# A change to a kernel

A Trainium2 kernel in Tile for eight cores. Each change is traced through the code before it is run; then its result is given, and at the end why.

## The inputs

From the reference program:

~~~python
kernel_name = 'mk_xattn_ffn_d1_seqx_r4_1bff6b'
~~~

The reference program's inputs, by name, type and shape, before any split over the cores:

~~~text
x: bfloat16 [4, 512, 512]
ctx_2048: bfloat16 [4, 512, 512]
L0_xattn_Wq: bfloat16 [512, 512]
L0_xattn_Wk: bfloat16 [512, 512]
L0_xattn_Wv: bfloat16 [512, 512]
L0_ffn_Wr: bfloat16 [512, 7]
L0_ffn_br: bfloat16 [7]
L0_ffn_gate_bias: bfloat16 [7]
L0_ffn_Wup: bfloat16 [7, 512, 512]
L0_ffn_bup: bfloat16 [7, 512]
L0_ffn_Wgate: bfloat16 [7, 512, 512]
L0_ffn_bgate: bfloat16 [7, 512]
L0_ffn_Wdown: bfloat16 [7, 512, 512]
L0_ffn_bdown: bfloat16 [7, 512]
L0_ffn_Wsu: bfloat16 [512, 512]
L0_ffn_bsu: bfloat16 [512]
L0_ffn_Wsg: bfloat16 [512, 512]
L0_ffn_bsg: bfloat16 [512]
L0_ffn_Wsd: bfloat16 [512, 512]
L0_ffn_bsd: bfloat16 [512]
~~~

## The kernel

This version passes the check below. Lines that stand in the diff are not repeated here, as marked.

~~~python
import numpy as np
# ... lines 2 to 7 stand in the diff
AF = mybir.ActivationFunctionType
OP = mybir.AluOpType
AX = mybir.AxisListType
def input_shard_spec():
    return {
        "x": (("core_a", "core_b"), "hbm", None),
        "ctx_2048": (("core_a", "core_b"), None, None),
    }
def kernel(tc, ins, outs):
    nc = tc.nc
    P = 128
    NT = 2
    out = outs[0]
    x_in = ins["x"][0]
    ctx_in = ins["ctx_2048"][0]
    const_np = np.zeros((P, 522), np.float32)
    ar = np.arange(P)
    const_np[:, 0:P] = np.eye(P)
    const_np[ar, P + ar // 16] = 1.0
    const_np[:, 136] = (ar // 16) % 2 == 0
    const_np[:, 137] = (ar // 16) % 2 == 1
    const_np[:, 138:266] = ar[:, None] < ar[None, :]
    const_np[:, 266:394] = 1.0
    const_np[:, 394:522] = ar[None, :]
    const_d = nc.inline_tensor(const_np)
    import contextlib
    es = contextlib.ExitStack()
    with es:
        es.enter_context(tc.manual_schedule())
        cpool = es.enter_context(tc.sbuf_pool(name="const", bufs=1))
        wpool = es.enter_context(tc.sbuf_pool(name="w", bufs=1))
        work = es.enter_context(tc.sbuf_pool(name="work", bufs=2))
        psM = es.enter_context(tc.psum_pool(name="psM", bufs=2))
        ea = es.enter_context(contextlib.ExitStack())
        apool = ea.enter_context(tc.sbuf_pool(name="attn", bufs=1))
        awork = ea.enter_context(tc.sbuf_pool(name="awork", bufs=2))
        psS = ea.enter_context(tc.psum_pool(name="psS", bufs=1))
# ... lines 45 to 51 stand in the diff
        Wq, Wk, Wv = ins["L0_xattn_Wq"], ins["L0_xattn_Wk"], ins["L0_xattn_Wv"]
        nc.sync.dma_start_transpose(out=wk[0][:], in_=Wk[0:256, :])
        nc.sync.dma_start_transpose(out=ctxT[:], in_=ctx_in)
        nc.sync.dma_start_transpose(out=wq[0][:], in_=Wq[0:P, :])
        nc.sync.dma_start_transpose(out=wk[1][:], in_=Wk[256:512, :])
        nc.sync.dma_start_transpose(out=wq[1][:], in_=Wq[P:512, :])
        nc.sync.dma_start_transpose(out=wk[2][:], in_=Wv[0:256, :])
        nc.sync.dma_start_transpose(out=wk[3][:], in_=Wv[256:512, :])
        nc.scalar.preload_act_table_set("natural_log_exp_and_others")
        wu, wg, wd = [], [], []
        for e in range(8):
            ts = []
            for k, (nm, snm) in enumerate((("L0_ffn_Wup", "L0_ffn_Wsu"), ("L0_ffn_Wgate", "L0_ffn_Wsg"), ("L0_ffn_Wdown", "L0_ffn_Wsd"))):
                t = wpool.tile([P, 4, 512], BF, name=f"w{k}_{e}")
                src = ins[snm][:, :] if e == 0 else ins[nm][e - 1]
                nc.sync.dma_start(out=t[:], in_=src.rearrange("(t p) i -> p t i", p=P))
                ts.append(t)
            wu.append(ts[0]); wg.append(ts[1]); wd.append(ts[2])
        wr = cpool.tile([P, 4, 7], BF, name="wr")
        nc.gpsimd.dma_start(out=wr[:], in_=ins["L0_ffn_Wr"].rearrange("(t p) e -> p t e", p=P))
        brow = cpool.tile([16, 512], BF, name="brow")
        nc.gpsimd.dma_start(out=brow[0:1, :], in_=ins["L0_ffn_bsu"][None, :])
        nc.gpsimd.dma_start(out=brow[1:8, :], in_=ins["L0_ffn_bup"][:, :])
        nc.gpsimd.dma_start(out=brow[8:9, :], in_=ins["L0_ffn_bsg"][None, :])
        nc.gpsimd.dma_start(out=brow[9:16, :], in_=ins["L0_ffn_bgate"][:, :])
        bd = cpool.tile([8, 512], BF, name="bd")
        nc.gpsimd.dma_start(out=bd[7:8, :], in_=ins["L0_ffn_bsd"][None, :])
        nc.gpsimd.dma_start(out=bd[0:7, :], in_=ins["L0_ffn_bdown"][:, :])
# ... lines 80 to 89 stand in the diff
        nc.vector.memset(selw[:], 0.0)
        Vp = apool.tile([P, 4, 32, 17], BF, name="Vp")
        nc.gpsimd.memset(Vp[:, :, :, 16:17], 1.0)
        pw = psM.tile([P, 512], F32, name="pw", tag="M")
# ... lines 94 to 101 stand in the diff
        st = work.tile([P, NT, 6], F32, name="lnst")
        mv = work.tile([P, NT, 2], F32, name="lnmv")
        for t in range(NT):
# ... lines 105 to 110 stand in the diff
        build_selT(0, 1)
        build_selT(4, 5)
        xnT = apool.tile([P, 4, 256], BF, name="xnT")
        for t in range(NT):
            xn = awork.tile([P, 512], BF, name="xn", tag="xn")
            nc.vector.tensor_scalar(xn[:], xt[:, t, :], mv[:, t, 0:1], rs1[:, t:t + 1], op0=OP.subtract, op1=OP.mult)
# ... lines 117 to 171 stand in the diff
                for k in range(4):
                    nc.tensor.matmul(pvh[:, q * P:(q + 1) * P], ctxT[:, k, mt * P:(mt + 1) * P], wk[2 * half + q][:, k, 1:256:2], start=(k == 0), stop=(k == 3))
            nc.vector.tensor_copy(Vp[:, mt, half * 16:half * 16 + 16, 0:16], pvh[:].rearrange("p (h d) -> p h d", d=16))
        Sb = {}
        x2 = cpool.tile([P, NT, 512], F32, name="x2")
        x2T = [cpool.tile([P, 4, P], BF, name=f"x2T{t}") for t in range(NT)]
        xh = [cpool.tile([P, 512], BF, name=f"xh{t}") for t in range(NT)]
        order = [(0, 0), (1, 0), (0, 1), (1, 1), (0, 2), (0, 3), (1, 2), (1, 3)]
        steps = [(T, j, mt) for (T, j) in order for mt in range(4)]
        pps, exps, pvt = {}, {}, {}
        def emit_S(i):
            T, j, sub = steps[i]
            rp, mp = sub // 2, sub % 2
            Sb[i] = psS.tile([P, 2, 2, 256], F32, name="S", tag="S", bufs=2)
            for m2 in range(2):
                mt = 2 * mp + m2
                for b in range(2):
                    rg = 2 * rp + b
                    nc.tensor.matmul(Sb[i][:, b, m2, :], KT[j][32 * rg:32 * rg + 32, mt * P:(mt + 1) * P],
# ... lines 191 to 197 stand in the diff
                pvt[(T, j // 2)] = pv = psS.tile([P, 512], F32, name="pv", tag=f"pv{T}")
                nc.tensor.matmul(pv[:, 0:272], zer[:, 0:P], zer[:, 0:272], start=True, stop=False, skip_group_check=True)
            pv = pvt[(T, j // 2)]
            rp, mp = sub // 2, sub % 2
            for b in range(2):
                for par in range(2):
                    h = 8 * j + 2 * (2 * rp + b) + par
                    for m2 in range(2):
                        nc.tensor.matmul(pv[:, (h % 16) * 17:(h % 16) * 17 + 17], pps[i][:, b, m2, par * P:(par + 1) * P],
                                         Vp[:, 2 * mp + m2, h, :], start=False, stop=False, skip_group_check=True)
        st2 = [cpool.tile([P, 2, 6], F32, name=f"st2_{t}") for t in range(NT)]
        def post_half(T, half):
            pvv = pvt[(T, half)][:, 0:272].rearrange("p (h c) -> p h c", c=17)
            rz = work.tile([P, 16], F32, name="rz", tag="rz")
            nc.vector.reciprocal(rz[:], pvv[:, :, 16])
            at = work.tile([P, 256], F32, name="at", tag="at")
            nc.vector.tensor_tensor(at[:].rearrange("p (h d) -> p h d", d=16), pvv[:, :, 0:16], rz[:].unsqueeze(2).to_broadcast([P, 16, 16]), op=OP.mult)
            hs = slice(256 * half, 256 * half + 256)
            nc.vector.tensor_tensor(x2[:, T, hs], at[:], xt[:, T, hs], op=OP.add)
            nc.vector.bn_stats(st2[T][:, half, :], x2[:, T, hs])
        mv2, rs2, xl = {}, {}, {}
        def ln2_stat(T):
            mv2[T] = work.tile([P, 2], F32, name="mv2", tag="mv2")
            nc.vector.bn_aggr(mv2[T][:], st2[T][:].rearrange("p a b -> p (a b)"))
        def ln2_rstd(T):
# ... lines 223 to 232 stand in the diff
            pt = psM.tile([P, 4, P], BF, name="pt2", tag="M")
            for k in range(4):
# ... lines 235 to 268 stand in the diff
            nmx = work.tile([P, 1], F32, name="nmx", tag="nmx")
            nc.vector.tensor_reduce(nmx[:], gmt[T][:, 0:7], axis=AX.X, op=OP.max, negate=True)
            ex = work.tile([P, 8], F32, name="ex", tag="ex")
            se = work.tile([P, 1], F32, name="se", tag="se")
            nc.scalar.activation(ex[:, 0:7], gmt[T][:, 0:7], AF.Exp, bias=nmx[:], accum_out=se[:])
            rse = work.tile([P, 1], F32, name="rse", tag="rse")
            nc.vector.reciprocal(rse[:], se[:])
            prob[T] = cpool.tile([P, 8], F32, name=f"prob{T}")
            nc.gpsimd.memset(prob[T][:, 7:8], 1.0)
            nc.vector.tensor_scalar(prob[T][:, 0:7], ex[:, 0:7], rse[:], None, op0=OP.mult)
        OH = [cpool.tile([P, 7, P], BF, name=f"OH{t}") for t in range(NT)]
        posm = {}
        def positions(T):
            pp_ = psM.tile([P, 8], F32, name="ppos", tag="M")
            nc.tensor.matmul(pp_[:, 0:7], LT[:], mk[T][:], start=True, stop=(T == 0))
            if T == 1:
                nc.tensor.matmul(pp_[:, 0:7], ones[:], mk[0][:], start=False, stop=True)
            posm[T] = cpool.tile([P, 7], F32, name=f"posm{T}")
            nc.vector.tensor_tensor(posm[T][:], pp_[:, 0:7], pen2[T][:], op=OP.add)
# ... lines 288 to 332 stand in the diff
        iot = cpool.tile([P, P], BF, name="iot")
        bT = cpool.tile([P, 4, 16], F32, name="bT")
        def misc_consts():
            nc.vector.tensor_tensor(gbs[:], gb[:, 0, :], gb[:, 1, :], op=OP.add)
            nc.vector.tensor_copy(LT[:], cst[:, 138:266])
            nc.vector.tensor_copy(ones[:], cst[:, 266:394])
            nc.vector.tensor_copy(iot[:], cst[:, 394:522])
            ptb = psM.tile([P, 4, 16], BF, name="ptb", tag="M")
# ... lines 341 to 370 stand in the diff
            emit_exp(i)
            if i + 1 < n:
                emit_S(i + 1)
            if i >= 1:
                emit_PV(i - 1)
                if i - 1 == 11:
                    post_half(0, 0)
                if i - 1 == 15:
                    post_half(1, 0)
            for f in fill.get(i, []):
                f()
        emit_PV(n - 1)
# ... lines 383 to 422 stand in the diff
                for T in range(NT):
                    nc.tensor.matmul(pgx[:, k, :], xh[T][:, k * P:(k + 1) * P], OH[T][:, e - 1, :], start=(T == 0), stop=(T == 1))
# ... lines 425 to 439 stand in the diff
            ppt = psM.tile([8, P], BF, name="ppt", tag="M")
# ... lines 441 to 475 stand in the diff
~~~

## The check

Each version is built for the chip and then run in the instruction-level simulator with its race detector on. The run must end, and the outputs must be finite and agree with the reference within bounds. A version can fail by a data race, a semaphore race, a deadlock, NaN or inf, wrong values, a read of memory that it has not written, or a refusal by the build. The simulator fills memory that was never written with NaN and refuses most reads of bytes that still belong to an earlier tile. Tile gives a tile its slot at its first write; tiles of one tag take their slots in the order in which the code first writes them, while other ready work may be reordered; a deadlock over slots is found when the kernel is built.

## Change 1, to the kernel above

~~~diff
--- before.py
+++ after.py
@@ -2,6 +2,7 @@
 import concourse.bass as bass
 import concourse.tile as tile
 from concourse import mybir
+from concourse.libnrt import PhysicalAddress, get_dma_mask_from_physical, logical_to_physical_core_id
 BF = mybir.dt.bfloat16
 F32 = mybir.dt.float32
 I32 = mybir.dt.int32
@@ -45,7 +46,7 @@
         xt = cpool.tile([P, NT, 512], BF, name="xt")
         nc.sync.dma_start(out=xt[:], in_=x_in.rearrange("(t p) d -> p t d", p=P))
         cst = cpool.tile([P, 522], F32, name="cst")
-        nc.gpsimd.dma_start(out=cst[:], in_=const_d[:, :])
+        nc.scalar.dma_start(out=cst[:], in_=const_d[:, :])
         wq = [apool.tile([P, 4, P], BF, name="wq0"), apool.tile([P, 4, 384], BF, name="wq1")]
         wk = [apool.tile([P, 4, 256], BF, name=f"wk{i}") for i in range(4)]
         ctxT = apool.tile([P, 4, 512], BF, name="ctxT")
@@ -80,10 +81,9 @@
         gb = cpool.tile([P, 2, 7], BF, name="gb")
         nc.gpsimd.dma_start(out=gb[:, 0, :], in_=ins["L0_ffn_br"][None, :].to_broadcast([P, 7]))
         nc.gpsimd.dma_start(out=gb[:, 1, :], in_=ins["L0_ffn_gate_bias"][None, :].to_broadcast([P, 7]))
-        beps = cpool.tile([P, 3], F32, name="beps")
+        beps = cpool.tile([P, 2], F32, name="beps")
         nc.vector.memset(beps[:, 0:1], 1e-6)
         nc.vector.memset(beps[:, 1:2], 1e-5)
-        nc.vector.memset(beps[:, 2:3], -4.0)
         zer = cpool.tile([P, 512], BF, name="zer")
         nc.vector.memset(zer[:], 0.0)
         selw = cpool.tile([P, 184], BF, name="selw")
@@ -94,8 +94,6 @@
         for i in range(12):
             nc.tensor.matmul(pw[:], zer[:, 0:P], zer[:], start=True, stop=True)
         ident = cpool.tile([P, P], BF, name="ident")
-        nc.vector.tensor_copy(ident[:], cst[:, 0:P])
-        nc.vector.tensor_copy(selw[:, 56:64], cst[:, P:P + 8])
         selT = cpool.tile([P, 8, P], BF, name="selT")
         def build_selT(c0, c1):
             nc.vector.tensor_copy(selT[:, c0:c1, :].rearrange("p c (g i) -> p (c g) i", i=16), cst[:, 8 * c0:8 * c1].unsqueeze(2).to_broadcast([P, 8 * (c1 - c0), 16]))
@@ -105,6 +103,8 @@
             nc.vector.bn_stats(st[:, t, :], xt[:, t, :])
         for t in range(NT):
             nc.vector.bn_aggr(mv[:, t, :], st[:, t, :])
+        nc.vector.tensor_copy(ident[:], cst[:, 0:P])
+        nc.vector.tensor_copy(selw[:, 56:64], cst[:, P:P + 8])
         rs1 = work.tile([P, NT], F32, name="rs1")
         nc.scalar.activation(rs1[:], mv[:, :, 1], AF.Ln, bias=beps[:, 1:2])
         nc.scalar.activation(rs1[:], rs1[:], AF.Exp, scale=-0.5)
@@ -117,55 +117,83 @@
             pt = psM.tile([P, 4, P], BF, name="pt", tag="M")
             for k in range(4):
                 nc.tensor.transpose(pt[:, k, :], xn[:, k * P:(k + 1) * P], ident[:])
-            if t == 0:
-                nc.scalar.copy(xnT[:, :, t * P:(t + 1) * P], pt[:])
-            else:
-                nc.vector.tensor_copy(xnT[:, :, t * P:(t + 1) * P], pt[:])
+            nc.scalar.copy(xnT[:, :, t * P:(t + 1) * P], pt[:])
         KT = [apool.tile([P, 512], BF, name=f"KT{j}") for j in range(4)]
         Qm = [apool.tile([P, NT, 2, P], BF, name=f"Qm{j}") for j in range(4)]
         kr, qr, sk, sq = {}, {}, {}, {}
-        def k_raw(j, act=False):
-            pk = psM.tile([P, 512], F32, name="pk", tag="M")
-            for k in range(4):
-                nc.tensor.matmul(pk[:], wk[j][:, k, 0:256:2], ctxT[:, k, :], start=(k == 0), stop=(k == 3))
-            kr[j] = awork.tile([P, 512], BF, name="kr", tag="kr", bufs=3)
-            sk[j] = awork.tile([P, 512], BF, name="sk", tag="sk", bufs=2)
-            nc.vector.tensor_copy(kr[j][:], pk[:])
-            if act:
-                nc.scalar.activation(sk[j][:], pk[:], AF.Square)
-            else:
+        def scratch(name, n, pool_s=False):
+            if pool_s:
+                t = psS.tile([P, 2, 2, 256], F32, name=name, tag="S", bufs=2)
+                return t[:, 0, :, :].rearrange("p a b -> p (a b)")[:, 0:n]
+            t = psM.tile([P, n], F32, name=name, tag="M")
+            return t[:]
+        pks = {}
+        def k_raw(j, parts=(0, 1, 2, 3), s_bank=False):
+            if 0 in parts:
+                pks[j] = scratch("pk", 512, s_bank)
+            pk = pks[j]
+            for k in parts:
+                nc.tensor.matmul(pk, wk[j][:, k, 0:256:2], ctxT[:, k, :], start=(k == 0), stop=(k == 3))
+            if 3 in parts:
+                kr[j] = awork.tile([P, 512], BF, name="kr", tag="kr", bufs=3)
+                sk[j] = awork.tile([P, 512], BF, name="sk", tag="sk", bufs=2)
+                nc.vector.tensor_copy(kr[j][:], pk)
                 nc.vector.tensor_tensor(sk[j][:], kr[j][:], kr[j][:], op=OP.mult)
         def q_raw(j, act=False):
-            pq = psM.tile([P, 256], F32, name="pq", tag="M")
+            pq = scratch("pq", 256)
             for k in range(4):
                 lw = wq[0][:, k, :] if j == 0 else wq[1][:, k, (j - 1) * P:j * P]
-                nc.tensor.matmul(pq[:], lw, xnT[:, k, :], start=(k == 0), stop=(k == 3))
+                nc.tensor.matmul(pq, lw, xnT[:, k, :], start=(k == 0), stop=(k == 3))
             qr[j] = awork.tile([P, 256], BF, name="qr", tag="qr", bufs=3)
             sq[j] = awork.tile([P, 256], BF, name="sq", tag="sq", bufs=2)
-            nc.vector.tensor_copy(qr[j][:], pq[:])
             if act:
-                nc.scalar.activation(sq[j][:], pq[:], AF.Square)
+                nc.scalar.activation(sq[j][:], pq, AF.Square)
+                nc.scalar.copy(qr[j][:], pq)
             else:
+                nc.vector.tensor_copy(qr[j][:], pq)
                 nc.vector.tensor_tensor(sq[j][:], qr[j][:], qr[j][:], op=OP.mult)
-        def rs_group(js):
-            pss = psM.tile([P, 512], F32, name="pss", tag="M")
+        psss = {}
+        def ssq(key, js, first=True, last=True, s_bank=False):
+            if first:
+                psss[key] = scratch("pss", 512, s_bank)
+            pss = psss[key]
             for i, j in enumerate(js):
-                nc.tensor.matmul(pss[:], selw[:, 56 - 8 * j:184 - 8 * j], sk[j][:], start=(i == 0), stop=False)
-                nc.tensor.matmul(pss[:], selw[:, 24 - 8 * j:152 - 8 * j], sq[j][:].unsqueeze(1).to_broadcast([P, 2, 256]), start=False, stop=(i == len(js) - 1))
+                nc.tensor.matmul(pss, selw[:, 24 - 8 * j:152 - 8 * j], sq[j][:].unsqueeze(1).to_broadcast([P, 2, 256]), start=(first and i == 0), stop=False)
+                nc.tensor.matmul(pss, selw[:, 56 - 8 * j:184 - 8 * j], sk[j][:], start=False, stop=(last and i == len(js) - 1))
+        rsbs = {}
+        def rsq(key):
             rs = awork.tile([P, 512], F32, name="rs", tag="rs", bufs=1)
-            nc.scalar.activation(rs[:], pss[:], AF.Ln, scale=1.0 / 16, bias=beps[:, 0:1])
-            rsb = awork.tile([P, 512], BF, name="rsb", tag="rsb")
-            nc.scalar.activation(rsb[:], rs[:], AF.Exp, scale=-0.5)
-            return rsb
-        def scale_kq(j, rsb):
-            pr2 = psM.tile([P, 256], F32, name="pr2", tag="M")
-            nc.tensor.matmul(pr2[:], selT[:, 4 + j, :], rsb[:, 0:256], start=True, stop=True)
-            pr = psM.tile([P, 512], F32, name="pr", tag="M")
-            nc.tensor.matmul(pr[:], selT[:, j, :], rsb[:], start=True, stop=True)
-            for par in range(2):
-                nc.vector.scalar_tensor_tensor(Qm[j][:, :, par, :], qr[j][:].rearrange("p (t q) -> p t q", t=2), cst[:, 136 + par:137 + par],
-                                               pr2[:].rearrange("p (t q) -> p t q", t=2), op0=OP.mult, op1=OP.mult)
-            nc.vector.tensor_tensor(KT[j][:], kr[j][:], pr[:], op=OP.mult)
+            nc.scalar.activation(rs[:], psss[key], AF.Ln, scale=1.0 / 16, bias=beps[:, 0:1])
+            rsbs[key] = awork.tile([P, 512], BF, name="rsb", tag="rsb")
+            nc.scalar.activation(rsbs[key][:], rs[:], AF.Exp, scale=-0.5)
+        def scale_kq(j, key, s_bank=False):
+            rsb = rsbs[key]
+            pr2 = scratch("pr2", 256)
+            nc.tensor.matmul(pr2, selT[:, 4 + j, :], rsb[:, 0:256], start=True, stop=True)
+            pr = scratch("pr", 512, s_bank)
+            nc.tensor.matmul(pr, selT[:, j, :], rsb[:], start=True, stop=True)
+            def qm(T, par):
+                nc.vector.scalar_tensor_tensor(Qm[j][:, T, par, :], qr[j][:, T * P:(T + 1) * P], cst[:, 136 + par:137 + par],
+                                               pr2[:, T * P:(T + 1) * P], op0=OP.mult, op1=OP.mult)
+            if s_bank:
+                qm(0, 0)
+                qm(0, 1)
+                for hm in range(2):
+                    hs = slice(256 * hm, 256 * hm + 256)
+                    nc.vector.tensor_tensor(KT[j][:, hs], kr[j][:, hs], pr[:, hs], op=OP.mult)
+                qm(1, 0)
+                qm(1, 1)
+            else:
+                for par in range(2):
+                    nc.vector.scalar_tensor_tensor(Qm[j][:, :, par, :], qr[j][:].rearrange("p (t q) -> p t q", t=2), cst[:, 136 + par:137 + par],
+                                                   pr2.rearrange("p (t q) -> p t q", t=2), op0=OP.mult, op1=OP.mult)
+                nc.vector.tensor_tensor(KT[j][:], kr[j][:], pr, op=OP.mult)
+        def dummy(n=640):
+            t = psM.tile([P, 512], F32, name="dmy", tag="M")
+            while n > 0:
+                c = min(n, 512)
+                nc.tensor.matmul(t[:, 0:c], zer[:, 0:P], zer[:, 0:c], start=True, stop=True)
+                n -= c
         def v_part(half, mt):
             pvh = psM.tile([P, 256], F32, name="pvh", tag="M")
             for q in range(2):
@@ -191,7 +219,7 @@
                                      Qm[j][32 * rg:32 * rg + 32, T, :, :], start=True, stop=True)
         def emit_exp(i):
             pps[i] = awork.tile([P, 2, 2, 256], BF, name="pp", tag="pp", bufs=4)
-            nc.scalar.activation(pps[i][:], Sb[i][:], AF.Exp, scale=0.25, bias=beps[:, 2:3])
+            nc.scalar.activation(pps[i][:], Sb[i][:], AF.Exp, scale=0.25)
         def emit_PV(i):
             T, j, sub = steps[i]
             if (T, j // 2) not in pvt:
@@ -223,10 +251,11 @@
             rs2[T] = work.tile([P, 1], F32, name="rs2", tag="rs2")
             nc.scalar.activation(rs2[T][:], mv2[T][:, 1:2], AF.Ln, bias=beps[:, 1:2])
             nc.scalar.activation(rs2[T][:], rs2[T][:], AF.Exp, scale=-0.5)
-        def ln2_apply(T):
+        def ln2_hi(T):
+            nc.vector.tensor_scalar(xh[T][:], x2[:, T, :], mv2[T][:, 0:1], rs2[T][:], op0=OP.subtract, op1=OP.mult)
+        def ln2_lo(T):
             xf = work.tile([P, 512], F32, name="xf", tag="xf", bufs=1)
             nc.vector.tensor_scalar(xf[:], x2[:, T, :], mv2[T][:, 0:1], rs2[T][:], op0=OP.subtract, op1=OP.mult)
-            nc.vector.tensor_copy(xh[T][:], xf[:])
             xl[T] = work.tile([P, 512], BF, name="xl", tag="xl")
             nc.vector.tensor_tensor(xl[T][:], xf[:], xh[T][:], op=OP.subtract)
         def ln2_tr(T, eng):
@@ -235,34 +264,39 @@
                 nc.tensor.transpose(pt[:, k, :], xh[T][:, k * P:(k + 1) * P], ident[:])
             eng(x2T[T][:], pt[:])
         pgs = {}
-        def gate_mm(T, eng):
+        xlT = {}
+        def lo_tr(T, eng):
             pt = psM.tile([P, 4, P], BF, name="pt3", tag="M")
             for k in range(4):
                 nc.tensor.transpose(pt[:, k, :], xl[T][:, k * P:(k + 1) * P], ident[:])
-            xlT = work.tile([P, 4, P], BF, name="xlT", tag="xlT")
-            eng(xlT[:], pt[:])
+            xlT[T] = work.tile([P, 4, P], BF, name="xlT", tag="xlT")
+            eng(xlT[T][:], pt[:])
+        def gate_mm(T):
             pg = psM.tile([P, 8], F32, name="pg", tag="M")
             for k in range(4):
                 nc.tensor.matmul(pg[:, 0:7], x2T[T][:, k, :], wr[:, k, :], start=(k == 0), stop=False)
             for k in range(4):
-                nc.tensor.matmul(pg[:, 0:7], xlT[:, k, :], wr[:, k, :], start=False, stop=(k == 3))
+                nc.tensor.matmul(pg[:, 0:7], xlT[T][:, k, :], wr[:, k, :], start=False, stop=(k == 3))
             pgs[T] = pg
         mk, gmt, pen2, prob = {}, {}, {}, {}
+        gbt, m8t = {}, {}
         def top2(T):
             pg = pgs[T]
-            gbi = work.tile([P, 8], F32, name="gbi", tag="gbi")
+            gbi = gbt[T] = work.tile([P, 8], F32, name="gbi", tag="gbi")
             nc.gpsimd.memset(gbi[:, 7:8], -3.0e38)
             nc.vector.tensor_tensor(gbi[:, 0:7], pg[:, 0:7], gbs[:, 0:7], op=OP.add)
-            g = work.tile([P, 8], F32, name="g", tag="g")
-            nc.vector.tensor_tensor(g[:, 0:7], pg[:, 0:7], gb[:, 0, :], op=OP.add)
-            m8 = work.tile([P, 8], F32, name="m8", tag="m8")
+            m8 = m8t[T] = work.tile([P, 8], F32, name="m8", tag="m8")
             nc.vector.max(m8[:], gbi[:])
             mk[T] = cpool.tile([P, 7], BF, name=f"mk{T}")
             nc.vector.tensor_scalar(mk[T][:], gbi[:, 0:7], m8[:, 1:2], None, op0=OP.is_ge)
+            pen2[T] = cpool.tile([P, 7], F32, name=f"pen2_{T}")
+            nc.vector.tensor_scalar(pen2[T][:], gbi[:, 0:7], m8[:, 1:2], 1000.0, op0=OP.is_lt, op1=OP.mult)
+        def top2b(T):
+            pg, gbi, m8 = pgs[T], gbt[T], m8t[T]
+            g = work.tile([P, 8], F32, name="g", tag="g")
+            nc.vector.tensor_tensor(g[:, 0:7], pg[:, 0:7], gb[:, 0, :], op=OP.add)
             pen = work.tile([P, 8], F32, name="pen", tag="pen")
             nc.vector.tensor_scalar(pen[:, 0:7], gbi[:, 0:7], m8[:, 1:2], -1.0e30, op0=OP.is_lt, op1=OP.mult)
-            pen2[T] = cpool.tile([P, 7], F32, name=f"pen2_{T}")
-            nc.vector.tensor_scalar(pen2[T][:], gbi[:, 0:7], m8[:, 1:2], 1000.0, op0=OP.is_lt, op1=OP.mult)
             gmt[T] = work.tile([P, 8], F32, name="gm", tag="gm")
             nc.vector.tensor_tensor(gmt[T][:, 0:7], g[:, 0:7], pen[:, 0:7], op=OP.add)
         def probs(T):
@@ -288,45 +322,44 @@
         def onehot(T, e):
             nc.vector.tensor_scalar(OH[T][:, e - 1, :], iot[:], posm[T][:, e - 1:e], None, op0=OP.is_equal)
         uTs, hbs, gTs = {}, {}, {}
-        def up(e, key, rhs, tag, pool):
-            pu = pool.tile([P, 4, P], F32, name="pu", tag=tag)
-            for it in range(4):
+        pus, phs = {}, {}
+        def up_mm(e, key, rhs, tag, pool, its=(0, 1, 2, 3)):
+            if 0 in its:
+                pus[key] = pool.tile([P, 4, P], F32, name="pu", tag=tag)
+            for it in its:
                 for k in range(4):
-                    nc.tensor.matmul(pu[:, it, :], wu[e][:, k, it * P:(it + 1) * P], rhs[:, k, :], start=(k == 0), stop=(k == 3))
+                    nc.tensor.matmul(pus[key][:, it, :], wu[e][:, k, it * P:(it + 1) * P], rhs[:, k, :], start=(k == 0), stop=(k == 3))
+        def up_ev(e, key):
             uTs[key] = u = work.tile([P, 4, P], BF, name="uT", tag="uT", bufs=3)
-            nc.vector.tensor_tensor(u[:], pu[:], bT[:, :, e:e + 1].to_broadcast([P, 4, P]), op=OP.add)
-        def gate(e, key, tag, pool):
+            nc.vector.tensor_tensor(u[:], pus[key][:], bT[:, :, e:e + 1].to_broadcast([P, 4, P]), op=OP.add)
+        def gate_half(e, key, ih, tag, pool):
             u = uTs[key]
-            ph = pool.tile([P, 4, P], F32, name="ph", tag=tag)
-            hbs[key] = hb = work.tile([P, 4, P], BF, name="hb", tag="hb", bufs=3)
-            for ih in range(2):
-                for it in (2 * ih, 2 * ih + 1):
-                    for k in range(4):
-                        nc.tensor.matmul(ph[:, it, :], wg[e][:, k, it * P:(it + 1) * P], u[:, k, :], start=(k == 0), stop=(k == 3))
-                sl = slice(2 * ih, 2 * ih + 2)
-                nc.vector.tensor_tensor(hb[:, sl, :], ph[:, sl, :], bT[:, sl, 8 + e:9 + e].to_broadcast([P, 2, P]), op=OP.add)
-        def act_g(key):
-            u, hb = uTs[key], hbs[key]
-            th = work.tile([P, 4, P], BF, name="th", tag="th")
-            a = work.tile([P, 4, P], BF, name="aa", tag="aa")
-            gTs[key] = gT = work.tile([P, 4, P], BF, name="gT", tag="gT", bufs=3)
-            for ih in range(2):
-                sl = slice(2 * ih, 2 * ih + 2)
-                nc.scalar.activation(th[:, sl, :], hb[:, sl, :], AF.Tanh, scale=0.5)
-            nc.vector.tensor_tensor(a[:], hb[:], u[:], op=OP.mult)
-            for ih in range(2):
-                sl = slice(2 * ih, 2 * ih + 2)
-                nc.vector.tensor_scalar(th[:, sl, :], th[:, sl, :], 0.5, 0.5, op0=OP.mult, op1=OP.add)
-                nc.vector.tensor_tensor(gT[:, sl, :], a[:, sl, :], th[:, sl, :], op=OP.mult)
-        k_raw(0, act=True)
-        q_raw(0, act=True)
-        rsb0 = rs_group([0])
-        k_raw(1)
-        v_part(0, 0)
-        v_part(0, 1)
-        scale_kq(0, rsb0)
-        build_selT(1, 4)
-        build_selT(5, 8)
+            if ih == 0:
+                phs[key] = pool.tile([P, 4, P], F32, name="ph", tag=tag)
+                hbs[key] = work.tile([P, 4, P], BF, name="hb", tag="hb", bufs=3)
+            ph = phs[key]
+            for it in (2 * ih, 2 * ih + 1):
+                for k in range(4):
+                    nc.tensor.matmul(ph[:, it, :], wg[e][:, k, it * P:(it + 1) * P], u[:, k, :], start=(k == 0), stop=(k == 3))
+        def gate_ev(e, key, ih):
+            sl = slice(2 * ih, 2 * ih + 2)
+            nc.vector.tensor_tensor(hbs[key][:, sl, :], phs[key][:, sl, :], bT[:, sl, 8 + e:9 + e].to_broadcast([P, 2, P]), op=OP.add)
+        ths, aas = {}, {}
+        def act_th(key, ih):
+            if ih == 0:
+                ths[key] = work.tile([P, 4, P], BF, name="th", tag="th")
+            sl = slice(2 * ih, 2 * ih + 2)
+            nc.scalar.activation(ths[key][:, sl, :], hbs[key][:, sl, :], AF.Tanh, scale=0.5)
+        def act_a(key):
+            aas[key] = work.tile([P, 4, P], BF, name="aa", tag="aa")
+            nc.vector.tensor_tensor(aas[key][:], hbs[key][:], uTs[key][:], op=OP.mult)
+        def act_g(key, ih):
+            th = ths[key]
+            if ih == 0:
+                gTs[key] = cpool.tile([P, 4, P], BF, name=f"gT{key}")
+            sl = slice(2 * ih, 2 * ih + 2)
+            nc.vector.tensor_scalar(th[:, sl, :], th[:, sl, :], 0.5, 0.5, op0=OP.mult, op1=OP.add)
+            nc.vector.tensor_tensor(gTs[key][:, sl, :], aas[key][:, sl, :], th[:, sl, :], op=OP.mult)
         gbs = cpool.tile([P, 7], F32, name="gbs")
         LT = cpool.tile([P, P], BF, name="LT")
         ones = cpool.tile([P, P], BF, name="ones")
@@ -341,30 +374,46 @@
             for k in range(4):
                 nc.tensor.transpose(ptb[:, k, :], brow[:, k * P:(k + 1) * P], ident[0:16, 0:16])
             nc.vector.tensor_copy(bT[:], ptb[:])
-        box = {}
+        k_raw(0, s_bank=True)
+        q_raw(0, act=True)
+        ssq(0, [0], s_bank=True)
+        rsq(0)
+        k_raw(1)
+        v_part(0, 0)
+        v_part(0, 1)
+        scale_kq(0, 0, s_bank=True)
+        build_selT(1, 4)
+        build_selT(5, 8)
         fill = {
-            0: [lambda: v_part(0, 2), lambda: v_part(0, 3)],
-            1: [lambda: q_raw(1)],
-            3: [lambda: box.__setitem__("r1", rs_group([1]))],
-            4: [lambda: scale_kq(1, box["r1"])],
-            5: [misc_consts],
-            6: [lambda: k_raw(2)],
+            0: [lambda: v_part(0, 2)],
+            1: [lambda: v_part(0, 3)],
+            2: [lambda: q_raw(1)],
+            3: [lambda: ssq(1, [1])],
+            4: [lambda: rsq(1), lambda: k_raw(2, (0, 1))],
+            5: [lambda: scale_kq(1, 1)],
+            6: [lambda: k_raw(2, (2, 3))],
             7: [lambda: q_raw(2)],
-            8: [lambda: k_raw(3)],
-            9: [lambda: q_raw(3)],
-            10: [lambda: box.__setitem__("r2", rs_group([2, 3]))],
-            11: [lambda: scale_kq(2, box["r2"])],
-            12: [lambda: scale_kq(3, box["r2"])],
-            13: [lambda: v_part(1, 0)],
-            14: [lambda: v_part(1, 1)],
-            15: [lambda: v_part(1, 2)],
-            16: [lambda: v_part(1, 3)],
-            25: [lambda: post_half(0, 1), lambda: ln2_stat(0)],
-            28: [lambda: ln2_rstd(0), lambda: ln2_apply(0)],
-            29: [lambda: ln2_tr(0, nc.vector.tensor_copy), lambda: gate_mm(0, nc.vector.tensor_copy), lambda: top2(0)],
-            30: [lambda: probs(0), lambda: up(0, "s0", x2T[0], "M", psM)],
-            31: [lambda: gate(0, "s0", "M", psM), lambda: positions(0)],
+            8: [lambda: k_raw(3, (0, 1)), misc_consts],
+            9: [lambda: k_raw(3, (2, 3))],
+            10: [lambda: q_raw(3)],
+            11: [lambda: ssq(2, [2], last=False)],
+            12: [lambda: ssq(2, [3], first=False)],
+            13: [lambda: rsq(2), lambda: v_part(1, 0)],
+            14: [lambda: scale_kq(2, 2)],
+            15: [lambda: v_part(1, 1)],
+            16: [lambda: v_part(1, 2), lambda: scale_kq(3, 2)],
+            17: [lambda: v_part(1, 3)],
+            24: [lambda: post_half(0, 1), lambda: ln2_stat(0), dummy],
+            25: [dummy],
+            26: [lambda: ln2_rstd(0), lambda: ln2_hi(0), lambda: ln2_lo(0), dummy],
+            27: [lambda: ln2_tr(0, nc.vector.tensor_copy), dummy],
+            28: [lambda: lo_tr(0, nc.vector.tensor_copy), lambda: up_mm(0, "s0", x2T[0], "M", psM, (0,))],
+            29: [lambda: gate_mm(0), lambda: top2(0), lambda: up_mm(0, "s0", x2T[0], "M", psM, (1, 2)), lambda: top2b(0)],
+            30: [lambda: up_mm(0, "s0", x2T[0], "M", psM, (3,)), lambda: up_ev(0, "s0"), lambda: probs(0)],
+            31: [lambda: positions(0), lambda: gate_half(0, "s0", 0, "M", psM)],
         }
+        for i in range(18, 24):
+            fill[i] = [dummy]
         n = len(steps)
         emit_S(0)
         for i in range(n):
@@ -383,40 +432,39 @@
         post_half(1, 1)
         ln2_stat(1)
         ln2_rstd(1)
-        act_g("s0")
+        gate_half(0, "s0", 1, "M", psM)
+        gate_ev(0, "s0", 0)
+        gate_ev(0, "s0", 1)
+        act_a("s0")
         ea.close()
         psE = es.enter_context(tc.psum_pool(name="psE", bufs=1))
-        acc = [psE.tile([P, 512], F32, name=f"acc{t}") for t in range(NT)]
-        def down_shared(T):
-            for k in range(4):
-                nc.tensor.matmul(acc[T][:], gTs[f"s{T}"][:, k, :], wd[0][:, k, :], start=(k == 0), stop=False, skip_group_check=True)
-        ln2_apply(1)
+        acc = [psE.tile([P, NT, 256], F32, name=f"acc{h}") for h in range(2)]
+        act_th("s0", 0)
+        act_th("s0", 1)
+        ln2_hi(1)
+        ln2_tr(1, nc.scalar.copy)
+        ln2_lo(1)
+        lo_tr(1, nc.scalar.copy)
+        act_g("s0", 0)
+        act_g("s0", 1)
         for e in range(1, 8):
             onehot(0, e)
-        ln2_tr(1, nc.scalar.copy)
-        gate_mm(1, nc.scalar.copy)
-        down_shared(0)
-        top2(1)
-        up(0, "s1", x2T[1], "U", psE)
-        positions(1)
-        onehot(1, 1)
-        onehot(1, 2)
-        probs(1)
-        for e in range(3, 8):
-            onehot(1, e)
-        OHw = {}
-        pTe = {}
-        def combT(e):
+        def down_shared(T, first):
+            for h in range(2):
+                for k in range(4):
+                    nc.tensor.matmul(acc[h][:, T, :], gTs[f"s{T}"][:, k, :], wd[0][:, k, 256 * h:256 * h + 256], start=(first and k == 0), stop=False, skip_group_check=True)
+        OHw, pTe, xss = {}, {}, {}
+        def comb_w(e):
             for T in range(NT):
                 w = work.tile([P, P], BF, name="ohw", tag="ohw", bufs=4)
                 nc.vector.tensor_scalar(w[:], iot[:], posm[T][:, e - 1:e], prob[T][:, e - 1:e], op0=OP.is_equal, op1=OP.mult)
                 OHw[(T, e)] = w
+        def comb_t(e):
             pt = psM.tile([P, 2, P], BF, name="ptc", tag="M")
             for T in range(NT):
                 nc.tensor.transpose(pt[:, T, :], OHw[(T, e)][:], ident[:])
-            pTe[e] = work.tile([P, 2, P], BF, name="pTe", tag="pTe", bufs=3)
-            nc.vector.tensor_copy(pTe[e][:], pt[:])
-        xss = {}
+            pTe[e] = cpool.tile([P, 2, P], BF, name=f"pTe{e}")
+            nc.scalar.copy(pTe[e][:], pt[:])
         def gather(e):
             pgx = psM.tile([P, 4, P], F32, name="pgx", tag="M")
             for k in range(4):
@@ -425,15 +473,15 @@
             xss[e] = work.tile([P, 4, P], BF, name="xs", tag="xs")
             nc.scalar.copy(xss[e][:], pgx[:])
         ys = {}
-        def down(e):
-            py = psE.tile([P, 512], F32, name="py", tag="D", bufs=2)
-            for k in range(4):
-                nc.tensor.matmul(py[:], gTs[e][:, k, :], wd[e][:, k, :], start=(k == 0), stop=(k == 3))
-            ys[e] = work.tile([P, 512], BF, name="ys", tag="ys")
-            nc.scalar.copy(ys[e][:], py[:])
-        def combine(e, last=False):
+        def down(e, h, eng):
+            py = psE.tile([P, 256], F32, name="py", tag="D", bufs=2)
+            for k in range(4):
+                nc.tensor.matmul(py[:], gTs[e][:, k, :], wd[e][:, k, 256 * h:256 * h + 256], start=(k == 0), stop=(k == 3))
+            ys[(e, h)] = work.tile([P, 256], BF, name="ys", tag="ys", bufs=3)
+            eng(ys[(e, h)][:], py[:])
+        def combine(e, h):
             for T in range(NT):
-                nc.tensor.matmul(acc[T][:], pTe[e][:, T, :], ys[e][:], start=False, stop=last, skip_group_check=True)
+                nc.tensor.matmul(acc[h][:, T, :], pTe[e][:, T, :], ys[(e, h)][:], start=False, stop=(e == 7), skip_group_check=True)
         def bias_out(T):
             pb = work.tile([P, 8], BF, name="pb", tag="pb")
             nc.vector.tensor_copy(pb[:], prob[T][:])
@@ -441,35 +489,89 @@
             nc.tensor.transpose(ppt[:], pb[:], ident[:])
             pTb = work.tile([8, P], BF, name="pTb", tag="pTb")
             nc.vector.tensor_copy(pTb[:], ppt[:])
-            nc.tensor.matmul(acc[T][:], pTb[:], bd[:], start=False, stop=False, skip_group_check=True)
+            for h in range(2):
+                nc.tensor.matmul(acc[h][:, T, :], pTb[:], bd[:, 256 * h:256 * h + 256], start=False, stop=False, skip_group_check=True)
+        up_mm(0, "s1", x2T[1], "U", psE, (0, 1))
+        gate_mm(1)
+        top2(1)
+        up_mm(0, "s1", x2T[1], "U", psE, (2, 3))
+        positions(1)
+        onehot(1, 1)
+        up_ev(0, "s1")
+        top2b(1)
+        down_shared(0, True)
         gather(1)
-        gate(0, "s1", "H", psE)
-        act_g("s1")
+        for e in range(2, 8):
+            onehot(1, e)
+        probs(1)
+        comb_w(1)
+        comb_w(2)
+        for ih in range(2):
+            gate_half(0, "s1", ih, "H", psE)
+            gate_ev(0, "s1", ih)
+            act_th("s1", ih)
+        act_a("s1")
+        act_g("s1", 0)
+        act_g("s1", 1)
         for e in range(1, 8):
-            up(e, e, xss[e], "U", psE)
+            up_mm(e, e, xss[e], "U", psE)
+            up_ev(e, e)
             if e < 7:
                 gather(e + 1)
             if e == 1:
-                down_shared(1)
+                down_shared(1, False)
             else:
-                down(e - 1)
-            gate(e, e, "H", psE)
-            act_g(e)
-            combT(e)
-            if e == 1:
-                bias_out(0)
-                bias_out(1)
-            else:
-                combine(e - 1)
-        down(7)
-        combine(7, last=True)
-        ob = cpool.tile([P, NT, 512], BF, name="ob")
+                down(e - 1, 0, nc.scalar.copy)
+            comb_t(e)
+            for ih in range(2):
+                gate_half(e, e, ih, "H", psE)
+                gate_ev(e, e, ih)
+                act_th(e, ih)
+            act_a(e)
+            act_g(e, 0)
+            act_g(e, 1)
+            if e < 6:
+                comb_w(e + 2)
+            if e in (2, 3):
+                bias_out(e - 2)
+            if e > 1:
+                combine(e - 1, 0)
+        ob = [cpool.tile([P, NT, 256], BF, name=f"ob{h}") for h in range(2)]
         opool = es.enter_context(tc.sbuf_pool(name="opool", bufs=1))
-        every = opool.tile([P, 8, NT * 512], BF, name="every")
-        for T in range(NT):
-            nc.vector.tensor_tensor(ob[:, T, :], acc[T][:], x2[:, T, :], op=OP.add)
-        with tc.collective(replica_groups=[list(range(8))], shared_outs=[every[:]], sems=1) as cc:
-            (recv,) = cc.sems
-            cc.remote_dma_broadcast_einops(every[:], ob[:].rearrange("p t d -> p (t d)"), remote_sem=recv, repeat="R p f -> S p R f")
-            cc.wait_inc(recv, 16, acquire=[every[:]])
-        nc.sync.dma_start(out=out.rearrange("b (r t p) d -> p (b r) t d", r=2, t=2, p=P), in_=every[:].rearrange("p r (t d) -> p r t d", t=2))
+        every = [opool.tile([P, 7, NT * 256], BF, name=f"every{h}") for h in range(2)]
+        def finish_half(h):
+            hs = slice(256 * h, 256 * h + 256)
+            nc.vector.tensor_tensor(ob[h][:], acc[h][:], x2[:, :, hs], op=OP.add)
+        down(1, 1, nc.vector.tensor_copy)
+        down(7, 0, nc.scalar.copy)
+        combine(1, 1)
+        down(2, 1, nc.vector.tensor_copy)
+        combine(7, 0)
+        finish_half(0)
+        for e in range(3, 8):
+            down(e, 1, nc.scalar.copy if e % 2 else nc.vector.tensor_copy)
+            combine(e - 1, 1)
+        combine(7, 1)
+        finish_half(1)
+        out_v = out.rearrange("b (r t p) d -> p (b r) t d", r=2, t=2, p=P)
+        with tc.collective(replica_groups=[list(range(8))], shared_outs=[every[0][:], every[1][:]], sems=2) as cc:
+            for arm in tc.SwitchCoreId([mybir.EngineType.Pool, mybir.EngineType.SP], n=256):
+                rank = arm.logical % 8
+                base = arm.logical - rank
+                if rank == 0:
+                    cc.wait_entry_barrier(synchronizes=[every[0][:], every[1][:]])
+                    for h in range(2):
+                        hs = slice(256 * h, 256 * h + 256)
+                        inc = 0
+                        for r in range(1, 8):
+                            src = logical_to_physical_core_id(base + r, arm.node_id_4, trn_type="TRN2")
+                            inc += bin(get_dma_mask_from_physical(src, arm.pa.phys)).count("1")
+                        nc.sync.dma_start(out=out_v[:, 0, :, hs], in_=ob[h][:])
+                        cc.wait_inc(cc.sems[h], inc, acquire=[every[h][:]])
+                        nc.sync.dma_start(out=out_v[:, 1:8, :, hs], in_=every[h][:].rearrange("p r (t d) -> p r t d", t=2))
+                else:
+                    dst = logical_to_physical_core_id(base, arm.node_id_4, trn_type="TRN2")
+                    pa = PhysicalAddress.from_phys(dst, node_id=arm.node_id_4)
+                    for h in range(2):
+                        cc.remote_dma(every[h][:, rank - 1, :], ob[h][:].rearrange("p t d -> p (t d)"), remote_sem=cc.sems[h],
+                                      pid=pa.pnc, routing_id=pa.rid, dma_engine_mask=get_dma_mask_from_physical(arm.pa.phys, dst))
~~~

### Trace

1. The hunks in order.
- Import of three `libnrt` helpers.
- `cst` load moves to `nc.scalar`. `beps` shrinks to two columns. The `ident` and `selw` copies move after the layer-norm statistics, and both `xnT` copies go to ScalarE.
- `scratch` places `pk`, `pss` and `pr` of j=0 in tag "S". `k_raw` and `ssq` can split across steps. `scale_kq` gets a half-wise form, and `dummy` fills tag "M".
- `emit_exp` loses its bias. `ln2_apply`, `gate_mm`, `top2`, `up`, `gate` and `act_g` are split. `fill` is re-timed.
- `acc` becomes one tile per column half, [P, 2, 256]. `gT` and `pTe` go to `cpool`. `down` and `combine` take a half `h`.
- The broadcast becomes remote DMAs into rank 0, seven per column half, with two semaphores and per-rank arms.

2. Early constants. `ident` is first read by the `xn` transposes, and `selw[:, 56:64]` by `ssq(0, ...)`; both copies precede those reads in the code, and Tile tracks them. `cst` is a plain load, so the transpose-stream hazard does not apply. Uses of `beps` in the printed lines are columns 0 and 1 only, so [P, 2] is enough.

3. Exp without -4. q and k are RMS-normalised over 16 elements, so |q·k| is about 16 at most and 0.25·16 = 4, with exp near 55. The factor cancels through the ones column of `Vp`. The values stay finite.

4. PSUM banks. During attention: `psM` 2, "S" 2 × 4 KiB = 4 banks, pv0 and pv1 2; total 8. After `ea.close()`: `psM` 2, acc0 and acc1 2, U 1, H 1, D 2; total 8. The scratch view `t[:, 0, :, :]` is 512 fp32, one bank, and the "S" order is pk0, pss0, pr0, then `Sb[0]`. pr0 takes the slot that pk0 leaves after the DVE copy; `Sb[0]` follows the Ln of `rsq(0)`. These waits all point backwards.

5. Can the split `k_raw(2, (0, 1))` deadlock tag "M"? At fill 4 pk2 takes one slot and keeps it until fill 6. At fill 5 `scale_kq(1, 1)` writes pr2 and then pr with only one other slot. pr2 gets it after the Ln of pss1. pr must wait for pr2's release, which is the two `scalar_tensor_tensor` reads; these need pr2, `qr[1]` and `cst` only, and stand before the `KT` multiply on VectorE. The slot is given at first write from whatever is free, so pr takes pr2's slot and does not need pk2's. Only a strict rotation would put pr behind pk2, and the printed rule of slot at first write does not demand one. Closed on that rule.

6. Other "M" holds. Fill 8–9: pk3 plus ptb, two slots. Fill 11–13: pss2 is kept, with no other "M" tile until `rsq(2)`. Fill 28–30: pu is kept; pt3 then pg use the other slot, and pg ends with `top2b(0)`. Fill 31: ppos and ph. `dummy` tiles have a matmul as last access, so they release at once. After the loop, ph of s0 ends at `gate_ev("s0", 1)`, before `ln2_tr(1)` needs more than one slot.

7. SBUF rings. `kr` bufs 3: kr3 (fill 9) reuses kr0, last read before the loop. `sk` and `sq` bufs 2: index 3 reuses index 1, read at fill 3. `ohw` bufs 4: `comb_w(1)`, `comb_w(2)` fill it, and `comb_w(e + 2)` follows `comb_t(e)`. `ys` bufs 3: at the tail at most two are live, for example (7,0) and (2,1) after `combine(1, 1)`. SBUF growth: `gT` 9 KiB against 3, `pTe` 3.5 against 1.5; `every` shrinks from 16 to 14 KiB.

8. Reads moved early. `post_half(0, 1)` at fill 24: steps 16–23 are T=0, j=2 and 3, and `emit_PV(23)` runs in iteration 24 before the fills. Complete. `bT`, `gbs`, `LT` come at fill 8, before `gate_mm(0)`/`top2(0)` at 29 and `up_ev` at 30. `probs(0)` at 30 follows `top2b(0)`.

9. Does the shared `acc[h]` bank lose sums? Each half is 2 × 256 fp32, exactly 2 KiB. `down_shared(0, True)` sets start only at k=0 on T=0, which clears bits of the whole bank. `down_shared(1, False)` at e=1 finds T=1 columns clear: its first matmul overwrites, the later three add. This is the idiom the Trainium skill's PSUM page gives: first_mm only on the first matmul in the bank, disjoint columns. No later start touches it. h=0 receives combines 1–6 in the loop and 7 after it; h=1 receives 1, then 2–6, then 7. Both get `bias_out(0)` and `bias_out(1)` at e=2 and 3. Every term is added once.

10. `ssq(2, [2], last=False)` then `ssq(2, [3], first=False)`: one start over all 512 columns through the broadcast `sq`, then adds. `gate_half` starts at it=2 clear bits after it=0 and 1 have finished, and data stays. VectorE reading half 0 while TensorE writes half 1 of `ph` is serialised by Tile's bank tracking.

11. The gather. Each sender r writes `every[h][:, r - 1, :]`, [P, 512] from `ob[h]`, disjoint slots. Rank 0 waits for the sum of popcounts of masks from (src, rank 0), the same argument order as the sender's `get_dma_mask_from_physical(arm.pa.phys, dst)`. One semaphore per half, and the wait asks for the full total, so no partial count can satisfy it. `out_v[:, 0]` takes `ob`, `out_v[:, 1:8]` takes ranks 1–7; four writes cover the output once.

12. `every` reuses attention space on rank 0; can a sender write too soon? Rank 0 calls `cc.wait_entry_barrier(synchronizes=[...])` on both tiles, and they are listed in `shared_outs`. How senders wait inside `cc.remote_dma` is not printed. Ranks 1–7 no longer write `out`; whether their copy is compared is not printed either.

13. Weighing. No certain fault appears. The riskiest new access is the T=1 half of `acc[h]` without a start, closed by `start=(first and k == 0)` on T=0 issued earlier in the same bank. Remaining doubt lies in the collective's unseen handshake, the rank-0-only output and the slot policy of step 5. The forecast is a pass.

Verdict before the run: it passes the check (chance of passing: 77 in 100).

### Result

The version was refused by the build.

~~~text
ValueError: Not enough space for pool "awork" with 21.5 kb per partition, max_allocated=0 in MemoryType.SB. There was 20.25 kb per partition left
Pool allocated at kernel.py:51
~~~

## Trying a fix

The message says that pool `awork` needs 21.5 KB per partition where 20.25 KB is left, 1.25 KB short. The need counts out: `xn` 2, `kr` 3, `sk` 2, `qr` 1.5, `sq` 1, `rs` 2, `rsb` 2, `pp` 8. The change leaves that need alone and grows pools held beside it: nine `gT` tiles in `cpool` take 9 KB against 3, seven `pTe` 3.5 against 1.5, while `ys` saves 0.5, so 7.5 KB net. Step 7 listed this growth but set it against no remaining space, and `every` comes only after `ea.close()`. A repair must free 1.25 KB during attention. Every `act_g` call stands after `ea.close()`, so a pool opened there can hold all nine `gT` tiles in the vacated space, each still with its own slot. Moving them alone suffices.

~~~diff
--- before.py
+++ after.py
@@ -357,5 +357,5 @@
             th = ths[key]
             if ih == 0:
-                gTs[key] = cpool.tile([P, 4, P], BF, name=f"gT{key}")
+                gTs[key] = gpool.tile([P, 4, P], BF, name=f"gT{key}")
             sl = slice(2 * ih, 2 * ih + 2)
             nc.vector.tensor_scalar(th[:, sl, :], th[:, sl, :], 0.5, 0.5, op0=OP.mult, op1=OP.add)
@@ -438,4 +438,5 @@
         act_a("s0")
         ea.close()
+        gpool = es.enter_context(tc.sbuf_pool(name="gpool", bufs=1))
         psE = es.enter_context(tc.psum_pool(name="psE", bufs=1))
         acc = [psE.tile([P, NT, 256], F32, name=f"acc{h}") for h in range(2)]
~~~

Taking 9 KB from `cpool` raises what is left for `awork` from 20.25 to 29.25 KB, above 21.5. After `ea.close()` the new 9 KB and the 14 KB of `every` fit in the space of `awork` alone with the remainder beside it. The `gT` writes may wait for attention tiles, all used earlier in the code. The refusal hid every later stage, so the collective arms, the entry barrier and the output on rank 0 only remain the main risk. Chance of passing: 66 in 100.

The patched version passed the check.

The run confirms that moving `gT` to `gpool` clears the refusal and that nothing hidden behind it fails the check; the patched version was not run on a chip. The patch cures the fault. All nine `gT` tiles keep their own slots, but they now share bytes with attention tiles and may wait for their last uses. `comb_t` also runs only after `ea.close()`, so `pTe` could move the same way; no run tested that.

## Why change 1 failed

The deciding rule comes from the message: a pool must fit in what the pools open beside it leave over. Before the change `gT` and `pTe` were three-slot rings in `work`, and by the same figures about 27.75 KB was left for `awork`, 6.25 KB more than it needs.

On a chip. The build refuses this version, so no program exists and nothing reaches a chip.

The trace in hindsight. Step 7 went wrong. It found the growth of `gT` and `pTe`, then set beside it "`every` shrinks from 16 to 14 KiB" and formed no total. `every` belongs to `opool`, so its saving cannot pay for `const` while `awork` is live.

A sum was possible from printed shapes, before any padding: `w` 96 KiB, `attn` 30.25, `const` about 37 and `work` between 23 and 24, about 187 KiB together. The Trainium skill's SBUF page gives about 208 KiB usable per partition. That leaves roughly 21 KiB for an `awork` of 21.5. The message's figure for the space left differs slightly, but the verdict is the same.

Step 11 is loose as well: `cc.wait_inc` only declares the count, and the later DMA that reads `every[h]` waits for it. The slot order accepted in step 5 stands unchanged in the patched version, which passed.

To carry over. When a change makes a pool grow, for instance by moving ring tiles into one that stays open for the whole kernel, add up every pool live at the tightest moment. Do not credit savings in a pool that opens only after others have closed.
